# A change to a kernel

A Trainium2 kernel in raw Bass. Each change is traced through the code before it is run; then its result is given, and at the end why.

## The inputs

From the reference program:

~~~python
kernel_name = 'mk_adj_preln_d2_adj_r2_9b021c'
_drawn_inputs = setup_inputs
def setup_inputs(seed: int=0):
    np.random.seed(seed)
    _w = jnp.asarray
    def _rec_inputs():
        import jax
        import jax.numpy as jnp
        _gk = jax.random.key(seed)
        x = -0.0005207 + 1.001 * jax.random.normal(jax.random.fold_in(_gk, 1), (8192, 128), jnp.float32)
        _a = jax.random.bernoulli(jax.random.fold_in(_gk, 2), 0.00195312, (8192, 8192))
        _a = jnp.logical_or(_a, jnp.swapaxes(_a, -1, -2))
        _a = jnp.logical_or(_a, jnp.eye(8192, dtype=bool))
        adj = _a.astype(jnp.int32)
        return (x, adj)
    x, adj = _rec_inputs()
    def _L0_gnn_setup():
        import jax, jax.numpy as jnp
        import numpy as np
        N = 4096
        F_IN = 128
        F_OUT = 128
        ALPHA = 0.2
        NEG_BIG = -9000000000000000.0
        key = jax.random.key(seed)
        k1, k2, k3, k4 = jax.random.split(key, 4)
        h = jax.random.normal(k1, (N, F_IN), dtype=jnp.float32)
        adj = jax.random.randint(k2, (N, N), 0, 2, dtype=jnp.int32)
        W = jax.random.normal(k3, (F_IN, F_OUT), dtype=jnp.float32) * (1.414 / np.sqrt(F_IN))
        a = jax.random.normal(k4, (2 * F_OUT, 1), dtype=jnp.float32) * (1.414 / np.sqrt(2 * F_OUT))
        return {'h': h, 'adj': adj, 'W': W, 'a': a}
    _L0_gnn_all = _L0_gnn_setup()
    _L0_gnn_in = {k: v for k, v in _L0_gnn_all.items() if k in ('W', 'a')}
    del _L0_gnn_all
    def _L1_gnn_setup():
        import jax, jax.numpy as jnp
        import numpy as np
        N, D, H = (4096, 128, 128)
        KEEP_RATIO = 0.5
        TEMP = 1.0
        COS_EPS = 0.0001
        NEG = -9000000000000000.0
        def _cos_normalize(x):
            n = jnp.linalg.norm(x, axis=-1, keepdims=True)
            return x / jnp.maximum(n, COS_EPS)
        key = jax.random.key(seed)
        k1, k2, k3, k4 = jax.random.split(key, 4)
        features = jax.random.normal(k1, (N, D), dtype=jnp.float32)
        adj = jax.random.randint(k2, (N, N), 0, 2, dtype=jnp.int32)
        Wq = jax.random.normal(k3, (H, D), dtype=jnp.float32) * 0.001
        Wk = jax.random.normal(k4, (H, D), dtype=jnp.float32) * 0.001
        return {'features': features, 'adj': adj, 'Wq': Wq, 'Wk': Wk}
    _L1_gnn_all = _L1_gnn_setup()
    _L1_gnn_in = {k: v for k, v in _L1_gnn_all.items() if k in ('Wq', 'Wk')}
    del _L1_gnn_all
    return {'x': x, 'adj': adj, 'L0_gnn_W': _L0_gnn_in['W'], 'L0_gnn_a': _L0_gnn_in['a'], 'L1_gnn_Wq': _L1_gnn_in['Wq'], 'L1_gnn_Wk': _L1_gnn_in['Wk']}
def setup_inputs(seed=0):
    import zlib
    import numpy as np
    out = dict(_drawn_inputs(seed))
    spreads = {}
    factors = {}
    for name, (base, spread) in spreads.items():
        noise = np.random.default_rng([zlib.crc32(name.encode()), seed]).standard_normal(out[name].shape)
        drawn = base * np.exp(spread * noise) if base else spread * noise
        out[name] = jnp.asarray(drawn.astype(out[name].dtype))
    for name, factor in factors.items():
        out[name] = (out[name] * factor).astype(out[name].dtype)
    return out
~~~

## The kernel

This version passes the check below. Parts that the changes do not touch are left out, as marked.

~~~python
import numpy as np
import concourse.bass as bass
from concourse import mybir
from contextlib import ExitStack
F32, F16, I32 = mybir.dt.float32, mybir.dt.float16, mybir.dt.int32
ALU = mybir.AluOpType
ACT = mybir.ActivationFunctionType
AX = mybir.AxisListType
N, D, P = 8192, 128, 128
T = N // P
IW = 512
NI = N // IW
NJ = T // 2
STEP = 2048
RING = 4
RING0 = 8
LAG = 3
C0 = 1024
NC0 = N // C0
IT0 = C0 // P
U0 = T // (STEP // C0)
G0 = U0 // RING0
IT1 = IW // P
G1 = T // (STEP // IW) // RING
VW = D + 2
UW = 2 * D + 2
TG = T // 4
X_GROUPS = (0, 2, 4, 8, 12, TG)
LEAD = 7
EPS = 1e-5
ALPHA = 0.2
LIFT = 10.0
LIFT_V = 4.0
BELOW = 1.0 - 2.0 ** -11
EMPTY = 2.0 ** -110
COS_EPS = 1e-4
ZT = 4
UNIT = 64.0
TINY = 1e-30
LN = ("diff", "total", "m2", "dsq", "between", "var", "rstd", "nbias")
EPI0 = ("den", "neg", "elu", "x1", "stats") + LN + ("hi", "lo")
EPI1 = ("some", "max", "recip", "scale", "keep", "kept", "y")
def graph_layers(nc, x, adj, w, wt, a, wqk, out):
    ctx = ExitStack()
    with ctx:
        def sb(name, shape, dt=F32):
            return ctx.enter_context(nc.sbuf_tensor(name, shape, dt))
        def sem(name):
            return ctx.enter_context(nc.semaphore(name))
        a_rows = nc.dram_tensor("a_rows", [T, P], F32, kind="Internal").ap()
        x1_dram = nc.dram_tensor("x1_dram", [P, N], F32, kind="Internal").ap()
        h_dram = nc.dram_tensor("h_dram", [P, N], F32, kind="Internal").ap()
        ident = sb("ident", [P, P])
        a_sb = sb("a_sb", [P, 2])
        wqk_sb = sb("wqk_sb", [P, 2 * D])
        empty_w = sb("empty_w", [P, P])
        v_sum = sb("v_sum", [P, D + 1])
        stats2 = sb("stats2", [P, IT0, 6])
        small = sb("small", [P, 6, T])
        rstd = sb("rstd", [P, T])
        nbias = sb("nbias", [P, T])
        ab_col = sb("ab_col", [P, 2, T])
        ab_max = sb("ab_max", [P, 3])
        ab_top = sb("ab_top", [P, 3])
        shift = sb("shift", [P, 6])
        f_col = sb("f_col", [P, T])
        th_col = sb("th_col", [P, T])
        th_word = sb("th_word", [P, T])
        h_sums = sb("h_sums", [P, TG + 1])
        den = sb("den", [P, 4, IT0])
        norm = sb("norm", [P, 4, 8])
        warm = sb("warm", [P, 1])
        ring = sb("ring", [P, RING0, STEP])
        r_ring = sb("r_ring", [P, 2, C0])
        v_buf = sb("v_buf", [P, T * VW])
        q_buf = sb("q_buf", [P, 2, N], F16)
        u_buf = sb("u_buf", [P, T, UW], F16)
        hl_buf = sb("hl_buf", [P, 2, RING, STEP], F16)
        adj_ring = ring[:, 0:RING, :].bitcast(I32)
        p_ring = ring[:, RING:2 * RING, :]
        v0 = v_buf[:, :].rearrange("p (t c) -> p t c", c=VW)
        v2 = v_buf[:, :].bitcast(F16)
        v2_tiles = v2.rearrange("p (t c) -> p t c", c=2 * VW)
        k_buf = v_buf[:, 0:N].bitcast(F16).rearrange("p (s n) -> p s n", s=2)
        xs = q_buf[:, :, :].rearrange("p s n -> p (s n)").bitcast(F32)
        scratch = hl_buf[:, :, :, :].rearrange("p s r n -> p (s r n)").bitcast(F32)
        z_buf = scratch[:, 0:C0]
        e_buf = scratch[:, C0:2 * C0]
# ... lines 89 to 101 left out
        e_t = r_ring[:, 1, 0:IW]
        e_y = r_ring[:, 1, IW:2 * IW]
        bank = ctx.enter_context(nc.psum_tensor("bank", [P, 8, 512], F32))
        s_w = sem("weights_in")
# ... lines 106 to 132 left out
        s_sg = sem("mask_ready")
        s_p = sem("weights_ready")
        s_used = sem("weights_used")
        s_free = sem("layer0_sums_read")
        s_pre = sem("sums_preset")
        s_ev = sem("epilogue0_vector")
        s_ea = sem("epilogue0_scalar")
        s_x1w = sem("x1_written")
        s_hw = sem("h_written")
        s_hm = [sem("h_in0"), sem("h_in1")]
        s_ht = sem("ht_ready")
        s_htc = sem("ht_copied")
        s_qk = sem("qk_ready")
        s_sq = sem("squares_ready")
        s_n2 = sem("norm_step")
        s_nr = sem("norm_root")
        s_qn = sem("qk_scaled")
        s_qt = sem("qkt_ready")
        s_hi = sem("qk_high")
        s_lo = sem("qk_low")
        s_s = sem("scores_ready")
        s_e = sem("exp_ready")
        s_m = sem("masked")
        s_ph = sem("high_ready")
        s_pl = sem("low_ready")
        s_pv = sem("layer1_used")
        s_o = sem("layer1_sums_ready")
        s_ofree = sem("layer1_sums_read")
        s_fv = sem("epilogue1_vector")
        s_fin = sem("residual_in")
        s_out = sem("out_written")
        block = ctx.enter_context(nc.Block())
        def acc0(par, it):
            b, k = 3 * par + it // 3, it % 3
            return bank[:, b, k * (D + 1):(k + 1) * (D + 1)]
        def acc0_group(par, b):
            n = min(3, IT0 - 3 * b)
            return bank[:, 3 * par + b, 0:n * (D + 1)].rearrange("p (n c) -> p n c", n=n)
        def ht_bank(r):
            return bank[:, 6 + r, :]
        def qk_banks(r):
            return bank[:, 2 * r:2 * r + 2, :].rearrange("p b n -> p (b n)")
        def qkt_bank(i):
            return bank[:, 4 + i, :]
        def acc1(par, it):
            return bank[:, 4 + 2 * par + it // 2, (it % 2) * (D + 1):(it % 2 + 1) * (D + 1)]
        def slot(k, dt=F32):
            return ring[:, k, :].bitcast(dt) if dt != F32 else ring[:, k, :]
        def words0(k):
            return slot(k).rearrange("p (b j n) -> p b j n", b=2, j=2)
        def weights0(k, part):
            return slot(k, F16).rearrange("p (b j n s) -> p b j n s", b=2, j=2, s=2)[:, :, :, :, 1 - part]
        def chunks0(chunk):
            for c in range(NC0):
                chunk(c, c % 2)
        def chunks1(chunk):
            for i in range(NI):
                chunk(i, i % 2)
        SN0 = NC0 * G0
        @block.sync
        def _(sp):
            def load_x(i):
                q = slice(X_GROUPS[i] * IW, X_GROUPS[i + 1] * IW)
                sp.dma_start(xs[:, q], x[:, q]).then_inc(s_x[i], 16)
            load_x(0)
            load_x(1)
            sp.dma_start(w_ext[:, 0:D], w).then_inc(s_w, 16)
            sp.dma_start(wt_sb[:, :], wt).then_inc(s_w, 16)
            sp.dma_start(a_sb[:, :], a).then_inc(s_w, 16)
            sp.dma_start(wqk_sb[:, :], wqk).then_inc(s_w, 16)
            for i in range(2, len(X_GROUPS) - 1):
                load_x(i)
            adj_lanes = adj.rearrange("b j p n -> p b j n")
            def load0(c, j, k):
                sp.dma_start(slot(k, I32).rearrange("p (b j n) -> p b j n", b=2, j=1),
                             adj_lanes[:, bass.ds(2 * c, 2), bass.ds(j, 1), :]).then_inc(s_adj[k], 16)
            def load1(i, j, k):
                sp.dma_start(adj_ring[:, k, :].rearrange("p (b j n) -> p b j n", b=1, j=2),
                             adj_lanes[:, bass.ds(i, 1), bass.ds(2 * j, 2), :]).then_inc(s_adj[k], 16)
            for k in range(RING0):
                load0(0, k, k)
            sp.wait_ge(s_word, 2)
            sp.dma_start(a_rows[:, :], row_word).then_inc(s_aw, 16)
            sp.wait_ge(s_aw, 16)
            a_flat = a_rows.rearrange("t p -> (t p)")
            def load_r(c, par):
                row = a_flat[bass.ds(c * C0, C0)].rearrange("(o n) -> o n", o=1)
                sp.dma_start(r_ring[:, par, :], row.to_broadcast([P, C0])).then_inc(s_rin[par], 16)
            load_r(0, 0)
            def load_h(g, r):
                sp.dma_start(h_ring[:, r, :], h_dram[:, bass.ds(g * IW, IW)]).then_inc(s_hm[r], 16)
            def chunk(c, par):
                first = isinstance(c, int) and c == 0
                last = isinstance(c, int) and c == NC0 - 1
                def group(g):
                    for k in range(RING0):
                        sp.wait_ge(s_used, U0 * c + RING0 * (g - 1) + k + 1)
                        load0(c, RING0 * g + k, k)
# ... lines 231 to 255 left out
            def chunk1(i, par):
                first = isinstance(i, int) and i == 0
                def group(g):
                    for k in range(RING):
                        sp.wait_ge(s_m, RING * (G1 * i + g - 1) + k + 1)
                        load1(i, RING * g + k, k)
                if not first:
                    group(0)
                with sp.Fori(0, G1 - 1) as h:
                    group(h + 1)
            chunks1(chunk1)
        @block.gpsimd
        def _(pool):
            nc.gpsimd.memset(ident[:, :], 0.0).then_inc(s_ident, 1)
            pool.wait_ge(s_ident, 1)
            nc.gpsimd.affine_select(out=ident[:, :], in_=ident[:, :], compare_op=ALU.not_equal, fill=1.0,
                                    base=0, pattern=[[-1, P]], channel_multiplier=1).then_inc(s_ident, 1)
            nc.gpsimd.memset(empty_w[:, :], EMPTY).then_inc(s_const, 1)
            nc.gpsimd.memset(u_buf[:, :, D:D + 2], 1.0).then_inc(s_const, 1)
            pool.wait_ge(s_ab, 5)
            nc.gpsimd.partition_all_reduce(ab_top[:, :], ab_max[:, :], P, bass.bass_isa.ReduceOp.max).then_inc(s_top, 1)
        @block.scalar
        def _(act):
            act.wait_ge(s_wa, 1)
            nc.scalar.activation(w_ext[:, D:VW], bank[:, 7, 0:2], ACT.Copy).then_inc(s_wa_sb, 1)
            def copy_h1t(g, start=False):
                act.wait_ge(s_h1t, g + 1)
                if not start:
                    act.wait_ge(s_wh, g - 1)
                nc.scalar.activation(ht_ring[:, g % 2, :], bank[:, g % 2, :], ACT.Relu,
                                     accum_out=h_sums[:, g:g + 1]).then_inc(s_h1c, 1)
            def evac1(g):
                act.wait_ge(s_wh, g + 1)
                for b in range(2):
                    src = bank[:, 2 + 2 * (g % 2) + b, 0:2 * VW].rearrange("p (n c) -> p n c", n=2)
                    ins = nc.scalar.activation(v0[:, 4 * g + 2 * b:4 * g + 2 * b + 2, :], src, ACT.Copy)
                ins.then_inc(s_whc, 1)
            def root1(q):
                act.wait_ge(s_stat, len(LN) * q + LN.index("var") + 1)
                nc.scalar.activation(small[:, 4, 16 * q:16 * q + 16], small[:, 3, 16 * q:16 * q + 16],
                                     ACT.Sqrt).then_inc(s_sd, 1)
# ... lines 297 to 299 left out
            for g in range(TG):
                evac1(g)
                if g + 2 < TG:
                    copy_h1t(g + 2)
                if g % 4 == 0 and g // 4 < 3:
                    root1(g // 4 + 1)
                if g == TG - 4:
                    act.wait_ge(s_ident, 2)
                    nc.scalar.activation(warm[:, :], ident[:, 0:1], ACT.Exp)
            act.wait_ge(s_vsum, 1)
            nc.scalar.activation(v_sum[:, 0:D], bank[:, 6, 0:D], ACT.Copy).then_inc(s_vsum, 1)
            act.wait_ge(s_at, 1)
            act.wait_ge(s_ab, 13)
            nc.scalar.activation(at_sb, bank[0:T, 7, 0:P], ACT.Exp, bias=shift[0:T, 1:2]).then_inc(s_atc, 1)
            nc.scalar.activation(th_col[:, :], th_col[:, :], ACT.Exp, bias=shift[:, 1:2]).then_inc(s_exp0, 1)
            act.wait_ge(s_ab, 16)
            nc.scalar.activation(f_col[:, :], f_col[:, :], ACT.Exp, bias=shift[:, 4:5]).then_inc(s_exp0, 1)
            def value_high(q):
                act.wait_ge(s_vz, q + 1)
                nc.scalar.activation(v2_tiles[:, ZT * q:ZT * q + ZT, 0:D + 1], vz_ring[:, q % 2, :, :],
                                     ACT.Copy).then_inc(s_vh, 1)
            def preset(par):
                for i in range(3):
                    g = acc0_group(par, i)
                    ins = nc.scalar.activation(g, v_sum[:, :].unsqueeze(1).to_broadcast([P, g.shape[1], D + 1]),
                                               ACT.Copy, scale=EMPTY)
                ins.then_inc(s_pre, 1)
            def epilogue(c, par):
                at = lambda step: len(EPI0) * c + EPI0.index(step) + 1
                def quotient():
                    act.wait_ge(s_ev, at("den"))
                    for it in range(IT0):
                        ins = nc.scalar.activation(z_buf[:, it * P:(it + 1) * P], acc0(par, it)[:, 0:D], ACT.Copy,
                                                   scale=den[:, 0, it:it + 1])
                    ins.then_inc(s_free, 1)
                    if not (isinstance(c, int) and c == NC0 - 1):
                        act.wait_ge(s_free, c + 1)
                        act.nop(nofuse=True)
                        preset(par)
                def exponential():
                    act.wait_ge(s_ev, at("neg"))
                    nc.scalar.activation(e_buf, e_buf, ACT.Exp).then_inc(s_ea, 1)
                def root():
                    act.wait_ge(s_ev, at("x1"))
                    act.dma_start(x1_dram[:, bass.ds(c * C0, C0)], xs[:, bass.ds(c * C0, C0)]).then_inc(s_x1w, 16)
                    act.wait_ge(s_ev, at("var"))
                    nc.scalar.activation(small[:, 4, 0:IT0], small[:, 3, 0:IT0], ACT.Sqrt).then_inc(s_ea, 1)
                def normalised(lo=0, hi=IT0):
                    if lo == 0:
                        act.wait_ge(s_ev, at("nbias"))
                        if not (isinstance(c, int) and c == 0):
                            act.wait_ge(s_hw, 16 * c)
# ... lines 352 to 358 left out
                    act.wait_ge(s_ea, 3 * c + 3)
                    act.dma_start(h_dram[:, bass.ds(c * C0, C0)], h_buf).then_inc(s_hw, 16)
                return quotient, exponential, root, normalised
            def chunk(c, par):
# ... lines 363 to 378 left out
            def copy_ht(g, r):
                act.wait_ge(s_ht, g + 1)
                nc.scalar.activation(ht_ring[:, r, :], ht_bank(r), ACT.Copy).then_inc(s_htc, 1)
# ... lines 382 to 388 left out
            def square(g, r):
                act.wait_ge(s_qk, g + 1)
                nc.scalar.activation(sq_buf, qk_banks(r), ACT.Square).then_inc(s_sq, 1)
            def high(g):
                act.wait_ge(s_qt, g + 1)
                act.nop(nofuse=True)
                nc.scalar.activation(q_buf[:, 0, bass.ds(g * IW, IW)], qkt_bank(0), ACT.Copy).then_inc(s_hi, 1)
                nc.scalar.activation(k_buf[:, 0, bass.ds(g * IW, IW)], qkt_bank(1), ACT.Copy).then_inc(s_hi, 1)
            def root(g):
                act.wait_ge(s_n2, 3 * g + 1)
                nc.scalar.activation(norm[:, 1, :], norm[:, 0, :], ACT.Sqrt).then_inc(s_nr, 1)
            def block_of(g, r, head=False):
                root(g)
                square(g + 1, 1 - r)
                copy_ht(g + 2, r)
                if not head:
                    high(g - 1)
# ... lines 406 to 423 left out
            def exps(n, k, halves=(0, 1)):
                for hf in halves:
                    act.wait_ge(s_s, 2 * n + hf + 1)
                    nc.scalar.activation(p_ring[:, k, hf * 1024:(hf + 1) * 1024],
                                         bank[:, 2 * hf:2 * hf + 2, :].rearrange("p b n -> p (b n)"), ACT.Exp,
                                         scale=1.0 / (UNIT * UNIT)).then_inc(s_e, 1)
            def high_part(n, k):
                act.wait_ge(s_m, n + 1)
                nc.scalar.activation(hl_buf[:, 0, k, :], p_ring[:, k, :], ACT.Copy).then_inc(s_ph, 1)
            def epilogue1(i, par):
                at = lambda step: len(EPI1) * i + EPI1.index(step) + 1
                def quotient():
                    act.wait_ge(s_fv, at("scale"))
                    for it in range(IT1):
                        ins = nc.scalar.activation(e_t[:, it * P:(it + 1) * P], acc1(par, it)[:, 0:D], ACT.Copy,
                                                   scale=den[:, 3, it:it + 1])
                    ins.then_inc(s_ofree, 1)
                def store():
                    act.wait_ge(s_fv, at("y"))
                    act.dma_start(out[:, bass.ds(i * IW, IW)], e_y).then_inc(s_out, 16)
                return quotient, store
            def residual(i):
                act.dma_start(e_x1, x1_dram[:, bass.ds(i * IW, IW)]).then_inc(s_fin, 16)
                act.dma_start(e_h, h_dram[:, bass.ds(i * IW, IW)]).then_inc(s_fin, 16)
            def chunk1(i, par):
                first = isinstance(i, int) and i == 0
                parts = {}
                if not first:
                    quotient, store = epilogue1(i - 1, 1 - par)
                    parts = {(1, 1): quotient, (2, 1): store, (2, 2): lambda: residual(i)}
                for g in range(G1):
                    for k in range(RING):
                        n = RING * (G1 * i + g) + k
                        if not (first and g == k == 0):
                            exps(n, k)
                        if not (first and g == k == 0):
                            high_part(n - 1, (k - 1) % RING)
                        if isinstance(g, int) and (g, k) in parts:
                            parts[g, k]()
# ... lines 463 to 473 left out
        def _(dve):
            V = nc.vector
            def variance(stats, lo, hi, at, done):
                me, mo = stats[:, lo:hi, 1], stats[:, lo:hi, 4]
                qe, qo = stats[:, lo:hi, 2], stats[:, lo:hi, 5]
                diff, total, sq, var = (small[:, i, lo:hi] for i in range(4))
                V.tensor_tensor(diff, me, mo, ALU.subtract).then_inc(done, 1)
                V.tensor_tensor(total, me, mo, ALU.add).then_inc(done, 1)
                V.tensor_tensor(sq, qe, qo, ALU.add).then_inc(done, 1)
                dve.wait_ge(done, at("m2"))
                V.tensor_tensor(var, diff, diff, ALU.mult).then_inc(done, 1)
                dve.wait_ge(done, at("dsq"))
                V.tensor_scalar(var, var, 0.25, EPS, ALU.mult, ALU.add).then_inc(done, 1)
                dve.wait_ge(done, at("between"))
                V.scalar_tensor_tensor(var, sq, 1.0 / D, var, ALU.mult, ALU.add).then_inc(done, 1)
            def scale_bias(lo, hi, at, done):
                V.reciprocal(rstd[:, lo:hi], small[:, 4, lo:hi]).then_inc(done, 1)
                dve.wait_ge(done, at("rstd"))
                V.scalar_tensor_tensor(nbias[:, lo:hi], small[:, 1, lo:hi], -0.5, rstd[:, lo:hi],
                                       ALU.mult, ALU.mult).then_inc(done, 1)
            def norm1(g):
                if g >= 2:
                    dve.wait_ge(s_h1t, g - 1)
                for k in range(4):
                    t = 4 * g + k
                    ins = V.tensor_scalar(h_ring[:, g % 2, k * P:(k + 1) * P], xs[:, t * P:(t + 1) * P],
                                          rstd[:, t:t + 1], nbias[:, t:t + 1], ALU.mult, ALU.add)
                ins.then_inc(s_h1, 1)
            ln_at = lambda q: (lambda step: len(LN) * q + LN.index(step) + 1)
            def statistics(g):
                if g >= TG:
                    return
                if g in X_GROUPS:
                    dve.wait_ge(s_x[X_GROUPS.index(g)], 16)
                for t in range(4 * g, 4 * g + 4):
                    ins = V.bn_stats(stats1[:, t, :], xs[:, t * P:(t + 1) * P])
                ins.then_inc(s_stats, 1)
            def quarter_variance(q):
                dve.wait_ge(s_stats, 4 * (q + 1))
                variance(stats1, 16 * q, 16 * q + 16, ln_at(q), s_stat)
            def quarter_scales(q):
                dve.wait_ge(s_sd, q + 1)
                scale_bias(16 * q, 16 * q + 16, ln_at(q), s_stat)
# ... lines 517 to 535 left out
            dve.wait_ge(s_whc, T // 4)
            V.tensor_scalar(ab_col[:, 0, :], v0[:, :, D], 1.0 - ALPHA, None, ALU.mult).then_inc(s_ab, 1)
            V.tensor_scalar(ab_col[:, 1, :], v0[:, :, D + 1], ALPHA - 1.0, None, ALU.mult).then_inc(s_ab, 1)
            V.reduce_max(ab_max[:, 2:3], v0[:, :, D + 1], AX.X).then_inc(s_ab, 1)
            dve.wait_ge(s_ab, 2)
# ... lines 541 to 549 left out
            V.tensor_scalar(th_col[:, :], ab_col[:, 1, :], top_a, None, ALU.min).then_inc(s_ab, 1)
            V.tensor_scalar(f_col[:, :], ab_col[:, 1, :], top_a, 0.0, ALU.subtract, ALU.max).then_inc(s_ab, 1)
            V.scalar_tensor_tensor(shift[:, 2:3], top_b, ALPHA - 1.0, top_a, ALU.mult, ALU.subtract).then_inc(s_ab, 1)
            dve.wait_ge(s_ab, 9)
            V.tensor_scalar(shift[:, 1:2], shift[:, 0:1], -1.0, LIFT, ALU.mult, ALU.add).then_inc(s_ab, 1)
            dve.wait_ge(s_ab, 11)
            V.tensor_tensor(f_col[:, :], f_col[:, :], v0[:, :, D + 1], ALU.add).then_inc(s_ab, 1)
            dve.wait_ge(s_ab, 12)
            V.scalar_tensor_tensor(shift[:, 3:4], shift[:, 2:3], 0.0, top_b, ALU.max, ALU.add).then_inc(s_ab, 1)
            dve.wait_ge(s_ab, 15)
            V.tensor_scalar(shift[:, 4:5], shift[:, 3:4], -1.0, LIFT_V, ALU.mult, ALU.add).then_inc(s_ab, 1)
            def split_words(word, x, done, first):
                halves = word.bitcast(F16).rearrange("p (n s) -> p n s", s=2)
                V.tensor_scalar(halves[:, :, 1], x, BELOW, None, ALU.mult).then_inc(done, 1)
                dve.wait_ge(done, first)
                V.tensor_tensor(halves[:, :, 0], x, halves[:, :, 1], ALU.subtract).then_inc(done, 1)
# ... lines 566 to 571 left out
            def value_scaled(q):
                if q >= 2:
                    dve.wait_ge(s_vl, q - 1)
                f4 = f_col[:, ZT * q:ZT * q + ZT].unsqueeze(2).to_broadcast([P, ZT, D + 1])
                V.tensor_tensor(vz_ring[:, q % 2, :, :], v0[:, ZT * q:ZT * q + ZT, 0:D + 1], f4,
                                ALU.mult).then_inc(s_vz, 1)
            def value_low(q):
                dve.wait_ge(s_vh, q + 1)
                tiles = v2_tiles[:, ZT * q:ZT * q + ZT, :]
                V.tensor_tensor(tiles[:, :, VW:VW + D + 1], vz_ring[:, q % 2, :, :], tiles[:, :, 0:D + 1],
                                ALU.subtract).then_inc(s_vl, 1)
            def epilogue(c, par):
                at = lambda step: len(EPI0) * c + EPI0.index(step) + 1
                def denominators():
                    dve.wait_ge(s_used, U0 * (c + 1))
                    for b in range(3):
                        g = acc0_group(par, b)
                        ins = V.reciprocal(den[:, 0, 3 * b:3 * b + g.shape[1]], g[:, :, D])
                    ins.then_inc(s_ev, 1)
                def negative():
                    dve.wait_ge(s_free, c + 1)
                    V.tensor_scalar(e_buf, z_buf, 0.0, None, ALU.min).then_inc(s_ev, 1)
                def residual():
                    dve.wait_ge(s_ea, 3 * c + 1)
                    V.scalar_tensor_tensor(z_buf, z_buf, 0.0, e_buf, ALU.max, ALU.add).then_inc(s_ev, 1)
                    dve.wait_ge(s_ev, at("elu"))
                    x1 = xs[:, bass.ds(c * C0, C0)]
                    V.scalar_tensor_tensor(x1, z_buf, -1.0, x1, ALU.add, ALU.add).then_inc(s_ev, 1)
                def moments():
                    dve.wait_ge(s_ev, at("x1"))
                    dve.nop(nofuse=True)
                    for it in range(IT0):
                        ins = V.bn_stats(stats2[:, it, :], xs[:, bass.ds(c * C0 + it * P, P)])
                    ins.then_inc(s_ev, 1)
                    dve.wait_ge(s_ev, at("stats"))
                    variance(stats2, 0, IT0, at, s_ev)
                def scales():
                    dve.wait_ge(s_ea, 3 * c + 2)
                    scale_bias(0, IT0, at, s_ev)
                def split():
                    dve.wait_ge(s_ea, 3 * c + 3)
                    h8 = h_buf.rearrange("p (t f) -> p t f", f=D)
                    hi = u_buf[:, bass.ds(c * IT0, IT0), 0:D]
                    V.tensor_copy(hi, h8).then_inc(s_ev, 1)
                    dve.wait_ge(s_ev, at("hi"))
                    V.tensor_tensor(u_buf[:, bass.ds(c * IT0, IT0), D + 2:UW], h8, hi, ALU.subtract).then_inc(s_ev, 1)
                return denominators, negative, residual, moments, scales, split
            def chunk(c, par):
                first = isinstance(c, int) and c == 0
                if first:
                    parts = {2 * q - 4: (lambda q=q: value_scaled(q)) for q in range(2, T // ZT)}
                    parts |= {2 * q - 3: (lambda q=q: value_low(q)) for q in range(2, T // ZT)}
                    value_scaled(0)
                    value_scaled(1)
                    value_low(0)
                    value_low(1)
                else:
                    parts = dict(zip((3, 7, 10, 11, 15, 19), epilogue(c - 1, 1 - par)))
                dve.wait_ge(s_rin[par], 8 * c + 16 - 8 * par)
                dve.nop(nofuse=True)
                for u in range(U0):
# ... lines 633 to 636 left out
                    for jj in range(2):
                        half = words0(k)[:, :, jj, :]
                        ins = V.scalar_tensor_tensor(half, r_ring[:, par, :].rearrange("p (b n) -> p b n", b=2),
                                                     th_word[:, 2 * u + jj:2 * u + jj + 1], half, ALU.max, ALU.mult)
                    ins.then_inc(s_p, 1)
                    if u in parts:
                        parts[u]()
            chunks0(chunk)
            denominators, negative, residual, moments, scales, split = epilogue(NC0 - 1, 1)
            denominators()
            negative()
            def norms(g):
                dve.wait_ge(s_sq, g + 1)
                V.reduce_sum(norm[:, 0, :], sq_buf.rearrange("p (v f) -> p v f", f=D), AX.X).then_inc(s_n2, 1)
            def scaled(g, r, start=False):
                dve.wait_ge(s_nr, g + 1)
                if not start:
                    dve.wait_ge(s_qt, g - 1)
                V.tensor_scalar(norm[:, 2, :], norm[:, 1, :], COS_EPS, 1.0 / UNIT, ALU.max, ALU.mult).then_inc(s_n2, 1)
                dve.wait_ge(s_n2, 3 * g + 2)
                V.reciprocal(norm[:, 3, :], norm[:, 2, :]).then_inc(s_n2, 1)
                dve.wait_ge(s_n2, 3 * g + 3)
                src = qk_banks(r).rearrange("p (v f) -> p v f", f=D)
                V.tensor_tensor(qk_ring[:, r, :].rearrange("p (v f) -> p v f", f=D), src,
                                norm[:, 3, :].unsqueeze(2).to_broadcast([P, 8, D]), ALU.mult).then_inc(s_qn, 1)
            def low(g):
                for i, buf in enumerate((q_buf, k_buf)):
                    dve.wait_ge(s_hi, 2 * g + i + 1)
                    at = bass.ds(g * IW, IW)
                    V.tensor_tensor(buf[:, 1, at], qkt_bank(i), buf[:, 0, at], ALU.subtract).then_inc(s_lo, 1)
            def block_of(g, r, head=False):
                norms(g)
                if not head:
                    low(g - 2)
                scaled(g, r, start=head)
            block_of(0, 0, head=True)
            residual()
            block_of(1, 1, head=True)
            moments()
            block_of(2, 0)
            scales()
            for g in range(3, 8):
                block_of(g, g % 2)
            split()
            with dve.Fori(0, NI // 2 - 4) as gg:
                for r in range(2):
                    block_of(2 * gg + r + 8, r)
            low(NI - 2)
            def mask(n, k, turn):
                dve.wait_ge(s_e, 2 * n + 2)
                dve.wait_ge(s_adj[k], 16 * (SN0 + turn + 1))
                V.scalar_tensor_tensor(p_ring[:, k, :], adj_ring[:, k, :], 0.0, p_ring[:, k, :],
                                       ALU.is_gt, ALU.mult).then_inc(s_m, 1)
            def low_part(n, k):
                dve.wait_ge(s_ph, n + 1)
                V.tensor_tensor(hl_buf[:, 1, k, :], p_ring[:, k, :], hl_buf[:, 0, k, :],
                                ALU.subtract).then_inc(s_pl, 1)
            def epilogue1(i, par):
                at = lambda step: len(EPI1) * i + EPI1.index(step) + 1
                s = bank[:, 4 + 2 * par:6 + 2 * par, 0:2 * (D + 1)].rearrange("p b (n c) -> p b n c", n=2)[:, :, :, D]
                c4 = lambda row: den[:, row, 0:IT1]
                c22 = lambda row: c4(row).rearrange("p (b n) -> p b n", b=2)
                def factors():
                    dve.wait_ge(s_pv, RING * G1 * (i + 1))
                    V.tensor_scalar(c22(1), s, 0.0, 0.5, ALU.is_gt, ALU.mult).then_inc(s_fv, 1)
                    V.tensor_scalar(c22(0), s, TINY, None, ALU.max).then_inc(s_fv, 1)
                    dve.wait_ge(s_fv, at("max"))
                    V.reciprocal(c4(2), c4(0)).then_inc(s_fv, 1)
                    dve.wait_ge(s_fv, at("recip"))
                    V.tensor_tensor(c4(3), c4(2), c4(1), ALU.mult).then_inc(s_fv, 1)
                    V.tensor_scalar(c4(0), c4(1), -1.0, 1.0, ALU.mult, ALU.add).then_inc(s_fv, 1)
                def kept():
                    dve.wait_ge(s_fv, at("keep"))
                    dve.wait_ge(s_fin, 32 * (i + 1))
                    if not (isinstance(i, int) and i == 0):
                        dve.wait_ge(s_out, 16 * i)
                    for it in range(IT1):
                        f = slice(it * P, (it + 1) * P)
                        ins = V.scalar_tensor_tensor(e_y[:, f], e_h[:, f], den[:, 0, it:it + 1], e_x1[:, f],
                                                     ALU.mult, ALU.add)
                    ins.then_inc(s_fv, 1)
                def total():
                    dve.wait_ge(s_fv, at("kept"))
                    dve.wait_ge(s_ofree, i + 1)
                    V.tensor_tensor(e_y, e_y, e_t, ALU.add).then_inc(s_fv, 1)
                return factors, kept, total
            def chunk1(i, par):
                first = isinstance(i, int) and i == 0
                parts = {}
                if not first:
                    factors, kept, total = epilogue1(i - 1, 1 - par)
                    parts = {(0, 3): factors, (1, 1): kept, (1, 3): total}
                for g in range(G1):
                    for k in range(RING):
                        turn = G1 * i + g
                        n = RING * turn + k
                        mask(n, k, turn)
                        if first and g == k == 0:
                            low(NI - 1)
                        else:
                            low_part(n - 1, (k - 1) % RING)
                        if isinstance(g, int) and (g, k) in parts:
                            parts[g, k]()
            chunks1(chunk1)
            low_part(NI * RING * G1 - 1, RING - 1)
            for part in epilogue1(NI - 1, 1):
                part()
        @block.tensor
        def _(pe):
            mm = nc.tensor.matmul
            pe.wait_ge(s_w, 64)
            mm(bank[:, 7, 0:2], wt_sb[:, :], a_sb[:, :], start=True, stop=True).then_inc(s_wa, 1)
            pe.wait_ge(s_ident, 2)
            def transpose(dst, src, done):
                for k in range(4):
                    f = slice(k * P, (k + 1) * P)
                    ins = nc.tensor.transpose(dst[:, f], src[:, f], ident[:, :])
                ins.then_inc(done, 1)
            def t1(g, r, start=False):
                pe.wait_ge(s_h1, g + 1)
                if not start:
                    pe.wait_ge(s_h1c, g - 1)
                transpose(bank[:, r, :], h_ring[:, r, :], s_h1t)
            def project(g, r, start=False):
                pe.wait_ge(s_h1c, g + 1)
                if not start:
                    pe.wait_ge(s_whc, g - 1)
                for k in range(4):
                    ins = mm(bank[:, 2 + 2 * r + k // 2, (k % 2) * VW:(k % 2 + 1) * VW],
                             ht_ring[:, r, k * P:(k + 1) * P], w_ext[:, :], start=True, stop=True)
                ins.then_inc(s_wh, 1)
# ... lines 768 to 780 left out
            pe.wait_ge(s_hsum, 1)
            mm(bank[:, 6, 0:D], h_sums[:, TG:TG + 1].to_broadcast([P, P]), w_ext[:, 0:D],
               start=True, stop=True).then_inc(s_vsum, 1)
            pe.wait_ge(s_ab, 8)
            nc.tensor.transpose(bank[0:T, 7, 0:P], ab_col[:, 0, :], ident[:, :]).then_inc(s_at, 1)
            pe.wait_ge(s_whc, T // 4)
            pe.wait_ge(s_const, 2)
            parts = ((0, 0), (0, 1), (1, 0))
            def t2(g, r, start=False):
                pe.wait_ge(s_hm[r], 8 * (g - r) + 16)
                if not start:
                    pe.wait_ge(s_htc, g - 1)
                transpose(ht_bank(r), h_ring[:, r, :], s_ht)
            def chunk(c, par):
                first = isinstance(c, int) and c == 0
                def group(g, peeled=False):
                    for k in range(RING0):
                        u = RING0 * g + k
                        if peeled and k == 0 and not first:
                            pe.wait_ge(s_pre, c)
                        if first:
                            pe.wait_ge(s_vl, 4 * g + k // 2 + 1)
                        pe.wait_ge(s_p, U0 * c + u + 1)
                        for jj in range(2):
                            j = 2 * u + jj
                            for it in range(IT0):
                                f = slice((it % 4) * P, (it % 4 + 1) * P)
                                for ps, us in parts:
                                    ins = mm(acc0(par, it), weights0(k, ps)[:, it // 4, jj, f],
                                             v2[:, bass.ds((2 * j + us) * VW, D + 1)],
                                             start=False, stop=False, skip_group_check=True)
                        ins.then_inc(s_used, 1)
                if first:
                    pe.wait_ge(s_vsum, 2)
                    for it in range(IT0):
                        mm(acc0(par, it), empty_w[:, :], v_sum[:, :], start=it % 3 == 0, stop=False, skip_group_check=True)
                group(0, peeled=True)
                with pe.Fori(0, G0 - 2) as h:
                    group(h + 1)
                if isinstance(c, int) and c == NC0 - 1:
                    t2(0, 0, True)
                    t2(1, 1, True)
                group(G0 - 1)
            chunks0(chunk)
            def qk(g, r, start=False):
                pe.wait_ge(s_htc, g + 1)
                if not start:
                    pe.wait_ge(s_qn, g - 1)
                for k in range(4):
                    ins = mm(qk_banks(r)[:, k * 2 * D:(k + 1) * 2 * D],
                             ht_ring[:, r, k * P:(k + 1) * P], wqk_sb[:, :], start=True, stop=True)
                ins.then_inc(s_qk, 1)
            def t3(g, r, start=False):
                pe.wait_ge(s_qn, g + 1)
                if not start:
                    pe.wait_ge(s_lo, 2 * g)
                for k in range(4):
                    for i in range(2):
                        v = (2 * k + i) * D
                        ins = nc.tensor.transpose(qkt_bank(i)[:, k * P:(k + 1) * P], qk_ring[:, r, v:v + D], ident[:, :])
                ins.then_inc(s_qt, 1)
            qk(0, 0, True)
            t2(2, 0)
            pe.wait_ge(s_free, NC0)
            qk(1, 1, True)
            qk(2, 0)
            t2(3, 1)
            t3(0, 0, True)
            with pe.Fori(0, NI // 2 - 2) as gg:
                for r in range(2):
                    g = 2 * gg + r + 2
                    qk(g + 1, 1 - r)
                    t2(g + 2, r)
                    t3(g - 1, 1 - r)
            qk(NI - 1, 1)
            t3(NI - 3, 1)
            def scores(i, g, k, start, halves=(0, 1)):
                n = RING * (G1 * i + g) + k
                for hf in halves:
                    if not start:
                        pe.wait_ge(s_e, 2 * (n - 1) + hf + 1)
                    for m in range(2):
                        j = 4 * (RING * g + k) + 2 * hf + m
                        for x, (qs, ks) in enumerate(parts):
                            ins = mm(bank[:, 2 * hf + m, :], q_buf[:, qs, bass.ds(j * P, P)],
                                     k_buf[:, ks, bass.ds(i * IW, IW)], start=(x == 0), stop=(x == 2))
                    ins.then_inc(s_s, 1)
            def values(i, q, k, par, head=False, tail=False):
                n = RING * G1 * i + q
                pe.wait_ge(s_pl, n + 1)
                for m in range(4):
                    j = 4 * q + m
                    for it in range(IT1):
                        f = slice(m * IW + it * P, m * IW + (it + 1) * P)
                        for ps, us in parts:
                            o = acc1(par, it)[:, 0:D + 1 - us]
                            v = u_buf[:, bass.ds(j, 1), us * (D + 2):us * (D + 2) + D + 1 - us]
                            ins = mm(o, hl_buf[:, ps, k, f], v.rearrange("p o c -> p (o c)"),
                                     start=head and m == 0 and it % 2 == 0 and (ps, us) == (0, 0),
                                     stop=tail and m == 3 and (ps, us) == (1, 0), skip_group_check=True)
                ins.then_inc(s_pv, 1)
            def chunk1(i, par):
                first = isinstance(i, int) and i == 0
                for k in range(RING):
                    if first and k == 3:
                        pe.wait_ge(s_lo, 2 * NI)
                    if not (first and k == 0):
                        scores(i, 0, k, False)
                    if k >= LAG:
                        values(i, k - LAG, k - LAG, par, head=(k == LAG))
                    elif not first:
                        values(i - 1, RING * G1 - LAG + k, RING - LAG + k, 1 - par, tail=(k == LAG - 1))
                with pe.Fori(0, G1 - 1) as h:
                    for k in range(RING):
                        scores(i, h + 1, k, False)
                        values(i, RING * h + k + RING - LAG, (k - LAG) % RING, par)
            pe.wait_ge(s_lo, 2)
            pe.wait_ge(s_qn, NI - 1)
            scores(0, 0, 0, True, (0,))
            t3(NI - 2, 0)
            pe.wait_ge(s_qn, NI)
            scores(0, 0, 0, True, (1,))
            t3(NI - 1, 1)
            chunks1(chunk1)
            for k in range(LAG):
                values(NI - 1, RING * G1 - LAG + k, RING - LAG + k, 1, tail=(k == LAG - 1))
def kernel(x, adj, L0_gnn_W, L0_gnn_a, L1_gnn_Wq, L1_gnn_Wk):
    import concourse.bacc as bacc
    from concourse.bass_utils import run_bass_kernel_spmd
    def lanes(m):
        return np.ascontiguousarray(np.asarray(m).reshape(T, P, D).transpose(1, 0, 2).reshape(P, N))
    arrays = {
        "x": lanes(x),
        "adj": np.ascontiguousarray(np.asarray(adj).T.reshape(NJ, 2, P, NI, IW).transpose(3, 0, 2, 1, 4)
                                    .reshape(NI, NJ, P, 2 * IW)),
        "w": np.ascontiguousarray(L0_gnn_W),
        "wt": np.ascontiguousarray(np.asarray(L0_gnn_W).T),
        "a": np.ascontiguousarray(np.asarray(L0_gnn_a).reshape(2, D).T),
        "wqk": np.ascontiguousarray(np.concatenate([np.asarray(L1_gnn_Wq).T, np.asarray(L1_gnn_Wk).T], axis=1)),
    }
    nc = bacc.Bacc("TRN2", target_bir_lowering=False, num_devices=1)
    args = [nc.dram_tensor(n, v.shape, mybir.dt.from_np(v.dtype), kind="ExternalInput").ap() for n, v in arrays.items()]
    args.append(nc.dram_tensor("out", (P, N), F32, kind="ExternalOutput").ap())
    graph_layers(nc, *args)
    r = run_bass_kernel_spmd(nc, [arrays], core_ids=[0])
    got = np.asarray(r.results[0]["out"])
    return np.ascontiguousarray(got.reshape(P, T, D).transpose(1, 0, 2).reshape(N, D))
~~~

## The check

Each version is built for the chip and then run in the instruction-level simulator with its race detector on. The run must end, and the outputs must be finite and agree with the reference within bounds. A version can fail by a data race, a semaphore race, a deadlock, NaN or inf, wrong values, a read of memory that it has not written, or a refusal by the build. The simulator fills memory that was never written with NaN and refuses most reads of bytes that still belong to an earlier tile.

## Change 1, to the kernel above

~~~diff
--- before.py
+++ after.py
@@ -39,7 +39,7 @@
 TINY = 1e-30
 LN = ("diff", "total", "m2", "dsq", "between", "var", "rstd", "nbias")
 EPI0 = ("den", "neg", "elu", "x1", "stats") + LN + ("hi", "lo")
-EPI1 = ("some", "max", "recip", "scale", "keep", "kept", "y")
+EPI1 = ("some", "max", "recip", "scale", "keep", "kept", "lows", "y")
 def graph_layers(nc, x, adj, w, wt, a, wqk, out):
     ctx = ExitStack()
     with ctx:
@@ -175,7 +175,9 @@
         def qkt_bank(i):
             return bank[:, 4 + i, :]
         def acc1(par, it):
-            return bank[:, 4 + 2 * par + it // 2, (it % 2) * (D + 1):(it % 2 + 1) * (D + 1)]
+            return bank[:, 4 + 2 * par + it // 2, (it % 2) * UW:(it % 2) * UW + D + 1]
+        def acc1_wide(par, it):
+            return bank[:, 4 + 2 * par + it // 2, 0:UW]
         def slot(k, dt=F32):
             return ring[:, k, :].bitcast(dt) if dt != F32 else ring[:, k, :]
         def words0(k):
@@ -693,7 +695,7 @@
                                 ALU.subtract).then_inc(s_pl, 1)
             def epilogue1(i, par):
                 at = lambda step: len(EPI1) * i + EPI1.index(step) + 1
-                s = bank[:, 4 + 2 * par:6 + 2 * par, 0:2 * (D + 1)].rearrange("p b (n c) -> p b n c", n=2)[:, :, :, D]
+                s = bank[:, 4 + 2 * par:6 + 2 * par, D:D + UW + 1:UW]
                 c4 = lambda row: den[:, row, 0:IT1]
                 c22 = lambda row: c4(row).rearrange("p (b n) -> p b n", b=2)
                 def factors():
@@ -718,6 +720,12 @@
                 def total():
                     dve.wait_ge(s_fv, at("kept"))
                     dve.wait_ge(s_ofree, i + 1)
+                    for it in range(0, IT1, 2):
+                        f = slice(it * P, (it + 1) * P)
+                        ins = V.scalar_tensor_tensor(e_y[:, f], acc1_wide(par, it)[:, D + 2:UW], den[:, 3, it:it + 1],
+                                                     e_y[:, f], ALU.mult, ALU.add)
+                    ins.then_inc(s_fv, 1)
+                    dve.wait_ge(s_fv, at("lows"))
                     V.tensor_tensor(e_y, e_y, e_t, ALU.add).then_inc(s_fv, 1)
                 return factors, kept, total
             def chunk1(i, par):
@@ -872,11 +880,14 @@
                     j = 4 * q + m
                     for it in range(IT1):
                         f = slice(m * IW + it * P, m * IW + (it + 1) * P)
-                        for ps, us in parts:
+                        if it % 2 == 0:
+                            v = u_buf[:, bass.ds(j, 1), :].rearrange("p o c -> p (o c)")
+                            mm(acc1_wide(par, it), hl_buf[:, 0, k, f], v, start=head and m == 0, stop=False,
+                               skip_group_check=True)
+                        for ps, us in parts[2:] if it % 2 == 0 else parts:
                             o = acc1(par, it)[:, 0:D + 1 - us]
                             v = u_buf[:, bass.ds(j, 1), us * (D + 2):us * (D + 2) + D + 1 - us]
-                            ins = mm(o, hl_buf[:, ps, k, f], v.rearrange("p o c -> p (o c)"),
-                                     start=head and m == 0 and it % 2 == 0 and (ps, us) == (0, 0),
+                            ins = mm(o, hl_buf[:, ps, k, f], v.rearrange("p o c -> p (o c)"), start=False,
                                      stop=tail and m == 3 and (ps, us) == (1, 0), skip_group_check=True)
                 ins.then_inc(s_pv, 1)
             def chunk1(i, par):
~~~

### Trace

1. Hunks in order.
 - `EPI1` gains "lows" before "y": every `at(step)` on `s_fv` that uses `len(EPI1)` moves from 7 to 8 per chunk.
 - `acc1` places odd `it` at column `UW` = 258 rather than 129. New `acc1_wide` covers columns 0:258. Banks stay 4 to 7.
 - `s` in `epilogue1` becomes a stepped slice of two banks.
 - `total` gains two `scalar_tensor_tensor` from PSUM into `e_y`, one increment of `s_fv`, and one wait.
 - `values` merges parts (0,0) and (0,1) into one wide matmul for even `it`; `start` moves to that matmul.

2. Column layout. D = 128 and UW = 258. Even `it`: `acc1` is 0:129 and wide is 0:258. Odd `it`: 258:387. A bank has 512 fp32 columns, so 387 fits and one output of 258 stays in one bank. Wide and odd regions meet at 258 without overlap. For par 0, it 0,1 use bank 4 and it 2,3 use bank 5; par 1 uses 6 and 7.

3. What does the wide matmul compute? `u_buf[:, j, :]` is high in 0:128, ones in 128:130, low in 130:258. Writers: `hi` into 0:D, gpsimd `memset(u_buf[:, :, D:D + 2], 1.0)`, and the `D + 2:UW` subtract in `split`. Column 129, not read before by these matmuls, is covered by the memset. PE waits `s_const` at 2 long before. Operand shape [128, 258] equals the output [128, 258]; both inputs are fp16. So columns 0:128 get high·high, 128 the denominator, 129 a duplicate nobody reads, 130:258 high·low. Then `parts[2:]` is ((1,0),): low·high plus low·ones into 0:129. The three products survive, with high·low held apart.

4. Accumulation bits. Are stale sums possible? Chunk i, q = 0, `head` true, m = 0:
 - it 0: wide with `start=True` clears bits over bank 4, then overwrites 0:258.
 - it 0, (1,0): `start=False`, bits set on 0:129, adds.
 - it 1, (0,0): `start=False` on 258:387, bits clear, overwrites and sets.
 - it 1, (0,1) on 258:386 and (1,0) on 258:387 add.
 - it 2 repeats in bank 5 with its own start.
 - m = 1: `start` false, everything adds.
The Trainium skill (PSUM) states that a first matmul clears the bits of the whole 2 KiB bank over the written quadrants, M = 128 covering all four, and that later matmuls without it overwrite where the bit is clear. Only one start per bank per chunk occurs, and it is issued first there. Middle trip q = 7: `head` false, adds only. Last, q = 15, `tail` only affects `stop`, which has no effect on the sum.

5. Denominator view. `D:D + UW + 1:UW` is 128:387:258, giving 128 and 386. Odd start 258 + 128 = 386 matches. Shape [P, 2 banks, 2] equals `c22`, a [P, 2, 2] view with (b, n) order it = 2b + n. A stepped PSUM read of fp32 is legal. The bank slice runs inside 512. ScalarE's `acc1(par, it)[:, 0:D]` follows the helper: 0:128 and 258:386.

6. Counts on `s_fv`. factors: some, max, recip, scale, keep = 5; kept = 6; lows = 7; y = 8. The final increments in code: kept one, the loop one (`ins` after it = 2), the final add one. Eight per chunk matches. For i = 0 `at("lows")` is 7 and `at("y")` 8; for i = 1 "some" is 9; for i = 15 "y" is 128. ScalarE's `at("scale")` = 4 + 8i uses the same tuple. All increments come from VectorE.

7. The new reads in `total`. `in0` is `acc1_wide(par, it)[:, 130:258]`, 128 columns in PSUM; the scalar is `den[:, 3, it]`; `in1` and the output are `e_y[:, f]`, SBUF. Only one tensor input is PSUM, which the PSUM rule allows. Is `den` row 3 complete? `kept` waited "keep", the increment after "scale". Is `e_y` complete? `dve.wait_ge(s_fv, at("kept"))` precedes. The final `tensor_tensor` rereads `e_y` after `dve.wait_ge(s_fv, at("lows"))`, so the same-engine read after write has a wait. Both new instructions write disjoint halves, 0:128 and 256:384.

8. Are the sums finished, and does ScalarE collide? `factors` waited `s_pv` at 16(i+1), covering the tail matmuls. `total` waits `s_ofree` at i + 1, put on the last quotient activation, so ScalarE's reads of both banks are over.

9. Does PE reuse the bank too early? No printed PE line waits `s_ofree`, so VectorE's reads must be ordered through something else. Epilogue of chunk 0 (banks 4,5) runs in chunk 1 at (1,3), n = 23. Banks 4,5 are next written by `values(2, 0, ..., head=True)`, which waits `s_pl` at 33. That increment comes from `low_part(32, 0)`, issued by VectorE after the wait on "lows" in chunk 1. So the reads finished before the increment that PE needs. Meanwhile in chunk 1 PE writes banks 6,7 and scores in 0 to 3. The same chain serves later i. The last epilogue has no later PE writer.

10. First use of the banks. Banks 4,5 earlier hold `qkt_bank`; the head of chunk 0 is at k = 3, after `pe.wait_ge(s_lo, 2 * NI)`, by which time VectorE has read both. ScalarE's copy is before, since `low` waits `s_hi`. Banks 6,7 held `ht_bank`; `qk` waits `s_htc` up to NI before chunk 1. The wider footprint changes no bank.

11. Deadlock? `total` waits `s_ofree`, raised by ScalarE's quotient at (1,1), which needs only "scale" from (0,3). The new wait is on an increment immediately ahead in VectorE's queue. `store` at (2,1) needs "y" from VectorE at (1,3), and VectorE's steps there need ScalarE's work only up to n = 23, issued before n = 25. No cycle.

12. Values. y = kept + scale·(high·high + low·high [+ high·low for odd it]) from `e_t`, plus scale·high·low for even it. Row 3 is the factor used by the quotient, so the result equals the earlier one up to rounding.

13. The last ScalarE epilogue lies in lines left out; it can only use `epilogue1`, whose printed counts agree. Forecast: the version passes. The riskiest new access is VectorE's PSUM read in `total`, since PE has no direct wait on it; `pe.wait_ge(s_pl, n + 1)` behind `dve.wait_ge(s_fv, at("lows"))` closes it.

Verdict before the run: it passes the check (chance of passing: 90 in 100).

### Result

The version passed the check. It also gave the right result on a Trainium2 chip.

## Why change 1 passed

A near version failed with a data race:

~~~text
PsumBankConflict: PSUM bank conflict (core 0): DVE READ(bank) and the earlier Activation READ(bank) both use PSUM bank 6, partitions 0-31, and nothing orders them: the earlier instruction is Activation instruction #1472 and engine DVE is only synchronized with Activation instructions through #1470.
Prior Instruction I-5458 : ACT Activation out=[dt.float32@r_ring_set+1152:[[2048, 128], [1, 128]]] in=[dt.float32@bank_set+3330:[[4096, 128], [1, 128]], 0, dt.float32@den_set+25:[[32, 128], [1, 1]], 0] func=ActivationFunctionType.Copy 
[cut]
~~~

From that version to this one:

~~~diff
--- before.py
+++ after.py
@@ -720,4 +720,5 @@
                 def total():
                     dve.wait_ge(s_fv, at("kept"))
+                    dve.wait_ge(s_ofree, i + 1)
                     for it in range(0, IT1, 2):
                         f = slice(it * P, (it + 1) * P)
@@ -726,5 +727,4 @@
                     ins.then_inc(s_fv, 1)
                     dve.wait_ge(s_fv, at("lows"))
-                    dve.wait_ge(s_ofree, i + 1)
                     V.tensor_tensor(e_y, e_y, e_t, ALU.add).then_inc(s_fv, 1)
                 return factors, kept, total
~~~

The new risk is VectorE reading PSUM while ScalarE reads the same bank. `total` now reads `acc1_wide(par, it)[:, D + 2:UW]`, and ScalarE's `quotient` reads `acc1(par, it)[:, 0:D]` of the same banks. The columns differ, but the Trainium skill (PSUM) puts the conflict at bank and quadrant, two reads included.

What keeps it right is `dve.wait_ge(s_ofree, i + 1)` ahead of the loop: `s_ofree` is incremented by the last of the four `quotient` activations, and ScalarE is FIFO.

The near version had that wait after "lows", just before the final add. It still protected `e_t`, but not the new reads. The message shows this: the ACT input `bank_set+3330` is 6·512 + 258, the odd tile in bank 6; its output at +1152 is the second tile of `e_t`. VectorE was ordered only through #1470.

The message does not say which chunk. Likely it is the closing `for part in epilogue1(NI - 1, 1)`: inside the loop, `mask` waits on `s_e` increments of `exps` issued after the quotient, which also orders the reads; the closing epilogue has no such `mask`.

The trace in hindsight. The forecast was right. Step 8 decided it: `s_ofree` at i + 1 sits on the last quotient activation and comes before the new reads, which is the order the near version lacked. Step 13 instead named reuse by PE as the riskiest access; step 9 closes that as well, with n = 23 and `s_pl` at 33 both recounting correctly. Step 13 rests in part on left-out lines, the closing ScalarE epilogue; the run settles that doubt, and with it the eight increments per chunk on `s_fv` and the stepped view of columns 128 and 386.

To carry over. When a change makes a second engine read a PSUM bank directly, check that its wait on the other engine's reads of that bank stands before the first new read, even if the columns differ and both only read. Check the closing epilogue separately, where waits that order the loop body may be missing.
